# A change to a kernel

A Trainium2 kernel in raw Bass. Each change is traced through the code before it is run; then its result is given, and at the end why.

## The inputs

From the reference program:

~~~python
kernel_name = 'mk_macaron_d4_jaxref_r8_a52e1c'
~~~

The reference program's inputs, by name, type and shape:

~~~text
L0_attn_x: float32 [8, 256, 128]
L0_attn_w_qkv: float32 [128, 384]
L0_attn_w_out: float32 [128, 128]
L0_ffn_wqkv: float32 [2, 128, 1536]
L0_ffn_q_scale: float32 [2, 64]
L0_ffn_k_scale: float32 [2, 64]
L0_ffn_wo: float32 [2, 512, 128]
L0_ffn_ln_g: float32 [2, 128]
L0_ffn_ln_b: float32 [2, 128]
L0_ffn_w1: float32 [2, 128, 682]
L0_ffn_b1: float32 [2, 682]
L0_ffn_w2: float32 [2, 341, 128]
L0_ffn_b2: float32 [2, 128]
L1_attn_w_qkv: float32 [128, 384]
L1_attn_b_qkv: float32 [384]
L1_attn_w_out: float32 [128, 128]
L1_attn_b_out: float32 [128]
L1_ffn_W_fc: float32 [512, 128]
L1_ffn_W_proj: float32 [128, 512]
L2_attn_random_phases: float32 [128]
L2_attn_W_mag: float32 [128, 128]
L2_attn_b_mag: float32 [128]
L2_attn_W_q: float32 [128, 128]
L2_attn_b_q: float32 [128]
L2_attn_ln_g: float32 [512]
L2_attn_ln_b: float32 [512]
L2_attn_W1: float32 [256, 512]
L2_attn_b1: float32 [256]
L2_attn_W2: float32 [128, 256]
L2_attn_b2: float32 [128]
L2_ffn_W: float32 [128, 128]
L2_ffn_b: float32 [128]
L2_ffn_V_r: float32 [128, 32]
L2_ffn_C: float32 [128, 32]
L3_attn_gamma: float32 [128]
L3_attn_w_qkva: float32 [384, 128]
L3_ffn_ln1_g: float32 [128]
L3_ffn_ln1_b: float32 [128]
L3_ffn_ln2_g: float32 [128]
L3_ffn_ln2_b: float32 [128]
L3_ffn_mha_wq: float32 [2, 128, 16, 8]
L3_ffn_mha_bq: float32 [2, 16, 8]
L3_ffn_mha_wk: float32 [2, 128, 16, 8]
L3_ffn_mha_bk: float32 [2, 16, 8]
L3_ffn_mha_wv: float32 [2, 128, 16, 8]
L3_ffn_mha_bv: float32 [2, 16, 8]
L3_ffn_mha_wo: float32 [2, 16, 8, 128]
L3_ffn_mha_bo: float32 [2, 128]
L3_ffn_mha_rw: float32 [128, 2]
L3_ffn_mha_rb: float32 [2]
L3_ffn_ffn_rw: float32 [128, 8]
L3_ffn_ffn_rb: float32 [8]
L3_ffn_fw1: float32 [8, 128, 256]
L3_ffn_fw2: float32 [8, 256, 128]
~~~

## The kernel

This version passes the check below. Parts that the changes do not touch are left out, as marked.

~~~python
from contextlib import ExitStack
import numpy as np
import concourse.bass as bass
from concourse import mybir
F32 = mybir.dt.float32
BF16 = mybir.dt.bfloat16
U32 = mybir.dt.uint32
ALU = mybir.AluOpType
ACT = mybir.ActivationFunctionType
AXX = mybir.AxisListType.X
P = 128
BATCH, SEQ = 8, 256
TOKENS = BATCH * SEQ
CHUNK = 512
NCHUNK = TOKENS // CHUNK
PER = CHUNK // SEQ
# ... lines 17 to 64 left out
        self.sem, self.base = sem, base
# ... lines 66 to 69 left out
        self.eng, self.sem, self.n = eng, sem, 0
    def did(self, inst):
        inst.then_inc(self.sem, 1)
        self.n += 1
    def wait_ge(self):
        self.eng.wait_ge(self.sem, self.n)
# ... lines 76 to 85 left out
def seqs(ap, n=PER):
    return ap.rearrange("p (b s) -> p b s", b=n)
def table(ap, n=PER):
# ... lines 89 to 91 left out
class Kern:
    def __init__(self, nc, ctx, ins, out):
# ... lines 94 to 104 left out
        self.probs = self.sbuf("probs", [P, 16 * BATCH])
# ... lines 106 to 135 left out
    def C(self, name):
# ... lines 137 to 146 left out
    def sig(self, name, per):
        return self.k.flag(name, per)
    def wait_ge(self, eng, flag, n):
        if n > 0:
            eng.wait_ge(flag.sem, flag.at(n))
# ... lines 152 to 159 left out
    def sync(self, eng):
        pass
class Norm(Stage):
    def __init__(self, k, src, dst, eps, sq, sd, scale=None, shift=None):
        super().__init__(k, "norm")
        self.src, self.dst, self.eps, self.sq, self.sd, self.scale, self.shift = src, dst, eps, sq, sd, scale, shift
        self.centered, self.squared, self.summed = self.sig("centered", NCHUNK), self.sig("squared", NCHUNK), self.sig("summed", NCHUNK)
        self.logged, self.inverted = self.sig("logged", NCHUNK), self.sig("inverted", NCHUNK)
        self.done = self.sig("done", NCHUNK)
    def sig(self, name, per):
        return self.k.flag(f"norm_{name}", per)
    def wait_done(self, eng, c):
        self.wait_ge(eng, self.done, c + 1)
    def tensor(self, eng, src_ready=None):
        k, ps = self.k, self.k.ps
        for c in range(NCHUNK + 1):
            if c < NCHUNK:
                if src_ready is not None:
                    src_ready(eng, c)
                k.mm(ps[:, 2 * c, :], k.K("center"), self.src[:, chunk(c)]).then_inc(self.centered.sem, 1)
            if c > 0:
                self.wait_ge(eng, self.squared, c)
                k.mm(ps[:, 2 * c - 1, :], k.K("mean"), self.sq[:, chunk(c - 1)]).then_inc(self.summed.sem, 1)
    def scalar(self, eng):
        k, ps, S = self.k, self.k.ps, self.k.nc.scalar
        S.preload_act_table_set("natural_log_exp_and_others")
        for c in range(NCHUNK + 1):
            if c < NCHUNK:
                self.wait_ge(eng, self.centered, c + 1)
                S.activation(self.sq[:, chunk(c)], ps[:, 2 * c, :], ACT.Square).then_inc(self.squared.sem, 1)
            if c > 0:
                sd = self.sd[:, chunk(c - 1)]
                self.wait_ge(eng, self.summed, c)
                S.activation(sd, ps[:, 2 * c - 1, :], ACT.Ln, bias=k.C(self.eps)).then_inc(self.logged.sem, 1)
                self.wait_ge(eng, self.logged, c)
                S.activation(sd, sd, ACT.Exp, scale=-0.5).then_inc(self.inverted.sem, 1)
    def vector(self, eng, ch):
        k, ps, V = self.k, self.k.ps, self.k.nc.vector
        for c in range(NCHUNK):
            self.wait_ge(eng, self.inverted, c + 1)
            d = self.dst[:, chunk(c)]
            if self.scale is None:
                h = V.tensor_tensor(d, ps[:, 2 * c, :], self.sd[:, chunk(c)], ALU.mult)
            else:
                ch.did(V.scalar_tensor_tensor(d, ps[:, 2 * c, :], k.C(self.scale), self.sd[:, chunk(c)], ALU.mult, ALU.mult))
                ch.wait_ge()
                h = V.tensor_scalar(d, d, k.C(self.shift), None, ALU.add)
            h.then_inc(self.done.sem, 1)
def shift_scalar(S, src, dst, cs):
    return S.activation(dst[0:64, cs], src[0:64, cs], ACT.Copy)
def shift_vector(V, src, dst, cs):
    dv, sv = seqs(dst[64:P, cs]), seqs(src[64:P, cs])
    V.memset(dv[:, :, 0:1], 0.0)
    return V.tensor_copy(dv[:, :, 1:SEQ], sv[:, :, 0:SEQ - 1])
class L0Norm(Stage):
    def __init__(self, k):
        super().__init__(k, "l0_norm")
        self.norm = Norm(k, k.X, k.X0, "eps5", self.arena.take(TOKENS), self.arena.take(TOKENS))
    def tensor(self, eng, ch):
        self.norm.tensor(eng)
    def scalar(self, eng, ch):
        self.norm.scalar(eng)
    def vector(self, eng, ch):
        self.norm.vector(eng, ch)
class L0Attend(Stage):
    GROUPS, BLOCKS, TILES = 2 * BATCH, 8, 4
    def __init__(self, k, l):
        super().__init__(k, "l0_attend")
        a = self.arena
        self.l, self.w = l, f"L0f{l}"
        self.H = [a.take(CHUNK) for _ in range(2)]
        self.tabs = [a.take(2 * SEQ).rearrange("p (t s) -> p t s", t=2) for _ in range(4)]
        self.y = [a.take(self.BLOCKS * CHUNK).rearrange("p (i s) -> p i s", i=self.BLOCKS) for _ in range(2)]
        self.prod = [a.take(2 * CHUNK).rearrange("p (t s) -> p t s", t=2) for _ in range(3)]
        self.sq = [a.take(CHUNK) for _ in range(self.BLOCKS)]
        self.sums = self.sq[2]
        self.va = [a.take(3 * INNER).rearrange("p (x c) -> p x c", x=3) for _ in range(3)]
        self.prob = [a.take(4 * SEQ).rearrange("p (j t s) -> p j t s", j=4, t=2) for _ in range(2)]
        self.probT = [a.take(2 * SEQ).rearrange("p (j t s) -> p j t s", j=2, t=2) for _ in range(4)]
        self.oT = [a.take(4 * SEQ).rearrange("p (j s) -> p j s", j=4) for _ in range(2)]
        self.rn = [a.take(64).rearrange("p (x m) -> p x m", x=4) for _ in range(2)]
        self.mx, self.negm, self.total, self.rinv = ([a.take(8) for _ in range(2)] for _ in range(4))
        C, N, G = NCHUNK, self.BLOCKS * NCHUNK, self.GROUPS
# ... lines 243 to 249 stand in the diff
        self.exped, self.inverted, self.scaled, self.turned, self.turn_copied = (
            self.sig(n, 2 * G) for n in ("exped", "inverted", "scaled", "turned", "turn_copied"))
        self.summed, self.added = self.sig("summed", BATCH), self.sig("added", BATCH)
    def steps(self):
        for G in range(-4, self.GROUPS + 3):
            yield G, G // 4 + 1, G % 4
    def batch_at(self, G):
        return (G - 4) // 2 if G >= 4 and G % 2 == 0 else None
    def live(self, G):
        return 0 <= G < self.GROUPS
    def project(self, eng, c, i):
        k, n = self.k, self.BLOCKS * c + i
        if i == 0:
            self.wait_ge(eng, self.low_shifted, c + 1)
            self.wait_ge(eng, self.high_shifted, c + 1)
        if i < 2:
            self.wait_ge(eng, self.v_copied, self.TILES * c - 1 + i)
        else:
            self.wait_ge(eng, self.squared, n - 1)
            self.wait_ge(eng, self.rotated, n - 1)
        k.mm(k.ps[:, 4 + i % 2, :], k.wp(self.w, "qkv")[:, i * P:(i + 1) * P], self.H[c % 2]).then_inc(self.projected.sem, 1)
    def value(self, eng, c, m):
        k, at = self.k, m * P
        if m < 2:
            self.wait_ge(eng, self.squared, self.BLOCKS * c + 7 + m)
            self.wait_ge(eng, self.rotated, self.BLOCKS * c + 7 + m)
        else:
            self.wait_ge(eng, self.v_copied, self.TILES * c + m - 1)
        k.mm(k.ps[:, 4 + m % 2, :], self.H[c % 2][:, at:at + P], k.wp(self.w, "qkv")[:, 2 * INNER:3 * INNER]).then_inc(self.valued.sem, 1)
    def norm_sums(self, eng, c):
        k = self.k
        self.wait_ge(eng, self.squared, self.BLOCKS * (c + 1))
        self.wait_ge(eng, self.normed, 4 * c)
        for half in range(2):
            for m in range(4):
                o = k.mm(k.ps[32 * m:32 * m + 32, 7, :], k.K("headsum"), self.sq[2 * m + half], start=half == 0, stop=half == 1)
        o.then_inc(self.norm_summed.sem, 1)
    def score(self, eng, G):
        k, ps, mm = self.k, self.k.ps, self.k.mm
        b, g, at = G // 2, G % 2, G // 2 % PER * SEQ
        y = self.y[b // PER % 2]
        self.wait_ge(eng, self.placed, self.BLOCKS * (b // PER) + 4)
        self.wait_ge(eng, self.normed, G + 1)
        self.wait_ge(eng, self.exped, 2 * G)
        for j in range(4):
            mm(ps[:, j, 0:SEQ], k.ident_b[:], k.local, stop=False)
        for half in range(2):
            for j in range(4):
                rows = slice(32 * j, 32 * j + 32)
                mm(ps[:, j, 0:P], y[rows, 2 * g + half, at:at + P], y[rows, 4 + 2 * g + half, at:at + P], start=False, stop=half == 1)
        for half in range(2):
            for w in range(2):
                q0 = at + P + w * WINDOW
                for j in range(4):
                    rows = slice(32 * j, 32 * j + 32)
                    o = mm(ps[w * WINDOW:(w + 1) * WINDOW, j, P:SEQ], y[rows, 2 * g + half, q0:q0 + WINDOW], self.keys(y[rows, 4 + 2 * g + half, at:at + SEQ], w),
                           start=False, stop=half == 1)
        o.then_inc(self.scored.sem, 1)
    def keys(self, y, w):
        parts = y.rearrange("p (x s) -> p x s", s=WINDOW)
        return parts[:, 2:4] if w else parts[:, 2:0:-1]
    def turn(self, eng, q):
        k, G, p = self.k, q // 2, q % 2
        self.wait_ge(eng, self.scaled, q + 1)
        if p:
            self.wait_ge(eng, self.turn_copied, q)
        else:
            self.wait_ge(eng, self.o_copied, G)
        self.wait_ge(eng, self.added, (G - 1) // 2)
        for j in range(2):
            for t in range(2):
                o = k.nc.tensor.transpose(k.ps[:, 6, (2 * j + t) * P:(2 * j + t + 1) * P], self.prob[G % 2][:, 2 * p + j, t, :], k.K("ident"))
        o.then_inc(self.turned.sem, 1)
    def weigh(self, eng, G):
# ... lines 324 to 330 stand in the diff
            for x, (t, s0, n) in enumerate(((0, 0, P), (1, 0, WINDOW), (1, WINDOW, WINDOW))):
                for j in range(2):
                    h, at = 4 * g + 2 * p + j, p * SEQ + t * P + s0
                    o = mm(k.ps[L0_DIM * j:L0_DIM * (j + 1), 6, at:at + n], va[:, x, h * L0_DIM:(h + 1) * L0_DIM], pt[:, j, t, s0:s0 + n])
        o.then_inc(self.weighed.sem, 1)
    def sum_heads(self, eng, b):
        k = self.k
        self.wait_ge(eng, self.o_copied, min(2 * b + 3, self.GROUPS))
        for j in range(4):
            o = k.mm(k.ps[:, 6, 0:SEQ], k.wp(self.w, "wo")[:, j * P:(j + 1) * P], self.oT[b % 2][:, j, :], start=j == 0, stop=j == 3)
        o.then_inc(self.summed.sem, 1)
    def tensor(self, eng, ch):
        k, ps = self.k, self.k.ps
        if self.r < DEPTH:
            eng.wait_ge(k.loaded[self.w], 16)
        for G, c, r in self.steps():
            ahead = c < NCHUNK
            if self.live(G):
                self.score(eng, G)
            if self.batch_at(G) is not None:
                self.sum_heads(eng, self.batch_at(G))
            if r == 2 and ahead:
                self.norm_sums(eng, c)
            if ahead and r < 2:
                self.piece(eng, c, r, 0)
            if self.live(G - 1):
                self.turn(eng, 2 * G - 2)
            if ahead:
                self.piece(eng, c, r, r < 2)
            if ahead and r == 2:
                self.wait_ge(eng, self.norm_copied, c + 1)
                for x in range(4):
                    o = k.nc.tensor.transpose(ps[:, 7, x * P:(x + 1) * P], self.sums[:, x * P:(x + 1) * P], k.K("ident"))
                o.then_inc(self.columned.sem, 1)
            if ahead and r == 3:
                self.spread_norms(eng, c, 0)
            if self.live(G - 1):
                self.turn(eng, 2 * G - 1)
            if ahead:
                self.piece(eng, c, r, 2 if r < 2 else 1)
            if ahead and r == 3:
                self.spread_norms(eng, c, 1)
            if self.live(G - 1):
                self.weigh(eng, G - 1)
            if ahead and r < 2:
                self.piece(eng, c, r, 3)
    def spread_norms(self, eng, c, b):
        k = self.k
        self.wait_ge(eng, self.widened, PER * c + b + 1)
        self.wait_ge(eng, self.normed, 2 * (PER * c + b))
        for g in range(2):
            for t in range(2):
                at, wide = g * SEQ + t * P, (2 * t + g) * P
                o = k.nc.tensor.transpose(k.ps[:, 7, at:at + P], self.sq[b][:, wide:wide + P], k.K("ident"))
        o.then_inc(self.spread.sem, 1)
    def piece(self, eng, c, r, n):
        if r < 2:
            self.project(eng, c, 4 * r + n)
        else:
            self.value(eng, c, 2 * (r - 2) + n)
    def exps(self, eng, G, p):
        k, S = self.k, self.k.nc.scalar
        b, g = G // 2, G % 2
        rn = self.rn[b // PER % 2]
        if p == 0:
            self.wait_ge(eng, self.topped, G + 1)
        self.wait_ge(eng, self.turned, 2 * (G - 2) + p + 1)
        for j in (2 * p, 2 * p + 1):
            for t in range(2):
                at = 2 * j + t
                o = S.activation(self.prob[G % 2][:, j, t, :], k.ps[:, j, t * P:(t + 1) * P], ACT.Exp, bias=self.negm[G % 2][:, at:at + 1],
                                 scale=rn[:, 2 * (b % PER) + t, 4 * g + j:4 * g + j + 1], accum_out=self.total[G % 2][:, at:at + 1])
        o.then_inc(self.exped.sem, 1)
    def square(self, eng, c, i):
        n = self.BLOCKS * c + i
        self.wait_ge(eng, self.projected, n + 1)
        self.wait_ge(eng, self.norm_summed, c)
        self.wait_ge(eng, self.spread, PER * c)
        self.k.nc.scalar.activation(self.sq[i], self.k.ps[:, 4 + i % 2, :], ACT.Square).then_inc(self.squared.sem, 1)
    def shift_low(self, eng, c):
        self.wait_ge(eng, self.valued, self.TILES * (c - 1))
        shift_scalar(self.k.nc.scalar, self.k.X0[:, chunk(c)], self.H[c % 2], slice(0, CHUNK)).then_inc(self.low_shifted.sem, 1)
    def scalar(self, eng, ch):
        k, ps, S = self.k, self.k.ps, self.k.nc.scalar
        self.shift_low(eng, 0)
        for G, c, r in self.steps():
            ahead = c < NCHUNK
            if ahead and r == 2:
# ... lines 419 to 422 left out
            if ahead and r < 2:
# ... lines 424 to 427 left out
            if ahead and r == 2:
                self.wait_ge(eng, self.columned, c + 1)
                rows = ps[:, 7, :].rearrange("p (x m d) -> p x m d", x=4, m=4)[:, :, :, 0:4]
                S.activation(self.rn[c % 2].rearrange("p x (m d) -> p x m d", m=4), rows, ACT.Sqrt, bias=k.C("zero")).then_inc(self.rooted.sem, 1)
# ... lines 432 to 436 left out
            if ahead and r < 2:
# ... lines 438 to 441 left out
    def rotate(self, eng, c, i):
# ... lines 443 to 446 left out
        x = self.k.ps[:, 4 + i % 2, :].rearrange("p (b s) -> p b s", b=PER).unsqueeze(1).to_broadcast([P, 2, PER, SEQ])
        tab = self.tabs[2 * (i // 4) + i % 2].unsqueeze(2).to_broadcast([P, 2, PER, SEQ])
        self.k.nc.vector.tensor_tensor(self.prod[n % 3].rearrange("p t (b s) -> p t b s", b=PER), x, tab, ALU.mult).then_inc(self.rotated.sem, 1)
    def value_copy(self, eng, c, m):
        b = PER * c + m // 2
        self.wait_ge(eng, self.valued, self.TILES * c + m + 1)
        self.wait_ge(eng, self.weighed, 2 * (b - 2))
        self.k.nc.vector.tensor_copy(self.va[b % 3][:, 2 * (m % 2), :], self.k.ps[:, 4 + m % 2, :]).then_inc(self.v_copied.sem, 1)
# ... lines 455 to 462 left out
    def shift_high(self, eng, c):
        self.wait_ge(eng, self.valued, self.TILES * (c - 1))
# ... lines 465 to 468 left out
    def vector(self, eng, ch):
        k, ps, V, l = self.k, self.k.ps, self.k.nc.vector, self.l
        self.shift_high(eng, 0)
        for x, name in enumerate("qk"):
            cos, sin = k.K(f"cos_{name}"), k.K(f"sin_{name}")
            for half in range(2):
                tab, col = self.tabs[2 * x + half], k.C(f"L0_{name}s{l}_{half}")
                V.tensor_scalar(tab[:, 0, :], cos, col, None, ALU.mult)
                t = V.tensor_scalar(tab[:, 1, :], sin, col, -1.0 if half else 1.0, ALU.mult, ALU.mult)
        ch.did(t)
        ch.wait_ge()
        for G, c, r in self.steps():
            ahead = c < NCHUNK
            if self.live(G):
                b, g = G // 2, G % 2
                rq = self.rn[b // PER % 2][:, 2 * (b % PER):2 * (b % PER) + 2, 4 * g:4 * g + 4].rearrange("p t j -> p j t")
                self.wait_ge(eng, self.scored, G + 1)
                ch.did(V.tensor_reduce(self.mx[G % 2], ps[:, 0:4, 0:SEQ].rearrange("p j (t s) -> p j t s", t=2), AXX, ALU.max))
                ch.wait_ge()
                V.scalar_tensor_tensor(self.negm[G % 2].rearrange("p (j t) -> p j t", t=2), self.mx[G % 2].rearrange("p (j t) -> p j t", t=2), -1.0, rq,
                                       ALU.mult, ALU.mult).then_inc(self.topped.sem, 1)
            b = self.batch_at(G)
            if b is not None:
                bs = slice(b * SEQ, (b + 1) * SEQ)
                self.wait_ge(eng, self.summed, b + 1)
                V.tensor_tensor(k.X0[:, bs], k.X0[:, bs], ps[:, 6, 0:SEQ], ALU.add).then_inc(self.added.sem, 1)
            if ahead and r < 2:
                self.read_piece(eng, c, r, 0)
            if self.live(G - 1):
                self.turn_copy(eng, 2 * G - 2)
            if ahead:
                self.read_piece(eng, c, r, r < 2)
            if self.live(G):
                self.invert(eng, ch, 2 * G)
            if ahead and r == 3:
                self.norm_keys(eng, c, 0)
            if self.live(G - 1):
                self.turn_copy(eng, 2 * G - 1)
            if ahead:
                self.read_piece(eng, c, r, 2 if r < 2 else 1)
            if self.live(G):
                self.invert(eng, ch, 2 * G + 1)
            if ahead and r < 2:
                self.read_piece(eng, c, r, 3)
            if ahead and r == 3:
                self.norm_keys(eng, c, 1)
            if ahead and r == 2:
                rn = self.rn[c % 2].rearrange("p x m -> p (x m)")
                self.wait_ge(eng, self.rooted, c + 1)
                ch.did(V.tensor_scalar(rn, rn, 1e-12, None, ALU.max))
                ch.wait_ge()
                V.reciprocal(rn, rn).then_inc(self.rn_ready.sem, 1)
            if r == 3 and c + 1 < NCHUNK:
                self.shift_high(eng, c + 1)
        self.wait_ge(eng, self.rn_ready, NCHUNK)
    def norm_keys(self, eng, c, b):
        for g in range(2):
            kb = self.y[c % 2][:, 4 + 2 * g:6 + 2 * g, b * SEQ:(b + 1) * SEQ]
            self.wait_ge(eng, self.spread, PER * c + b + 1)
            self.wait_ge(eng, self.placed, self.BLOCKS * (c + 1))
            sp = self.k.ps[:, 7, g * SEQ:(g + 1) * SEQ].unsqueeze(1).to_broadcast([P, 2, SEQ])
            self.k.nc.vector.tensor_tensor(kb, kb, sp, ALU.mult).then_inc(self.normed.sem, 1)
    def read_piece(self, eng, c, r, n):
        if r < 2:
            self.rotate(eng, c, 4 * r + n)
        else:
            self.value_copy(eng, c, 2 * (r - 2) + n)
    def place(self, eng, z):
        G, c, i = self.k.nc.gpsimd, z // 4, 2 * (z % 4)
        first, second = self.prod[(2 * z) % 3], self.prod[(2 * z + 1) % 3]
        y = self.y[c % 2]
        self.wait_ge(eng, self.rotated, 2 * z + 2)
        self.wait_ge(eng, self.scored, 4 * (c - 1))
        G.tensor_tensor(y[:, i, :], first[:, 0, :], second[:, 1, :], ALU.add).then_inc(self.placed.sem, 1)
        G.tensor_tensor(y[:, i + 1, :], second[:, 0, :], first[:, 1, :], ALU.add).then_inc(self.placed.sem, 1)
    def scale(self, eng, q):
        G, p = q // 2, q % 2
        pr = self.prob[G % 2][:, 2 * p:2 * p + 2].rearrange("p j t s -> p (j t) s")
        rinv = self.rinv[G % 2][:, 4 * p:4 * p + 4].unsqueeze(2).to_broadcast([P, 4, P])
        self.wait_ge(eng, self.inverted, q + 1)
        self.k.nc.gpsimd.tensor_tensor(pr, pr, rinv, ALU.mult).then_inc(self.scaled.sem, 1)
    def widen(self, eng, c, b):
        self.wait_ge(eng, self.rn_ready, c + 1)
        self.wait_ge(eng, self.norm_summed, c + 1)
# ... lines 553 to 566 stand in the diff
            if ahead and r == 3:
                self.widen(eng, c, 0)
                self.widen(eng, c, 1)
            if ahead and r < 2:
                self.place(eng, 4 * c + 2 * r)
            if self.live(G):
                self.scale(eng, 2 * G)
            if ahead and r < 2:
# ... lines 575 to 582 stand in the diff
        a = self.arena
        self.l, self.w, self.last = l, f"L0f{l}", last
        self.H2, self.N2 = a.take(TOKENS), a.take(TOKENS)
        self.norm = Norm(k, self.H2, self.N2, "eps5", a.take(TOKENS), a.take(TOKENS), f"L0_lg{l}", f"L0_lb{l}")
        self.g = [a.take(CHUNK) for _ in range(2)]
        self.hh = [a.take(3 * CHUNK) for _ in range(2)]
        self.low_shifted, self.high_shifted = self.sig("low_shifted", NCHUNK), self.sig("high_shifted", NCHUNK)
        self.up, self.gelued, self.gated = (self.sig(n, 3 * NCHUNK) for n in ("up", "gelued", "gated"))
        self.down, self.added = self.sig("down", NCHUNK), self.sig("added", NCHUNK)
    def tensor(self, eng, ch):
        k, ps, mm = self.k, self.k.ps, self.k.mm
        w1, w2 = k.wp(self.w, "w1"), k.wp(self.w, "w2")
        def src_ready(eng, c):
            self.wait_ge(eng, self.low_shifted, c + 1)
            self.wait_ge(eng, self.high_shifted, c + 1)
        self.norm.tensor(eng, src_ready)
        for c in range(NCHUNK):
            for j, (at, n) in enumerate(HID_BLOCKS):
                a = 2 * (j % 2)
                u = 3 * c + j
                if j == 0:
                    self.norm.wait_done(eng, max(c, 1))
                self.wait_ge(eng, self.gated, (u, u - 2, u - 1)[j])
                mm(ps[0:n, a, :], w1[:, at:at + n], self.N2[:, chunk(c)])
                mm(ps[0:n, a + 1, :], w1[:, HID + at:HID + at + n], self.N2[:, chunk(c)]).then_inc(self.up.sem, 1)
            ob = 4 + c % 2
            self.wait_ge(eng, self.gated, 3 * (c + 1))
            if c < 2:
                self.norm.wait_done(eng, 2)
            self.wait_ge(eng, self.added, c - 1)
            for j, (at, n) in enumerate(HID_BLOCKS):
                m = mm(ps[:, ob, :], w2[0:n, j * P:(j + 1) * P], self.hh[c % 2][0:n, j * CHUNK:(j + 1) * CHUNK], start=j == 0, stop=j == 2)
            m.then_inc(self.down.sem, 1)
    def scalar(self, eng, ch):
        k, ps, S = self.k, self.k.ps, self.k.nc.scalar
        for c in range(NCHUNK):
            shift_scalar(S, k.X0, self.H2, chunk(c)).then_inc(self.low_shifted.sem, 1)
        self.norm.scalar(eng)
        for c in range(NCHUNK):
            for j, (at, n) in enumerate(HID_BLOCKS):
                u = 3 * c + j
                self.wait_ge(eng, self.up, u + 1)
                self.wait_ge(eng, self.gated, (u, u - 2, u - 1)[j])
                S.activation(self.g[j % 2][0:n, :], ps[0:n, 2 * (j % 2) + 1, :], ACT.Gelu,
                             bias=k.C(f"L0_b1{self.l}_{3 + j}")[0:n, :]).then_inc(self.gelued.sem, 1)
    def vector(self, eng, ch):
        k, ps, V = self.k, self.k.ps, self.k.nc.vector
        for c in range(NCHUNK):
            shift_vector(V, k.X0, self.H2, chunk(c)).then_inc(self.high_shifted.sem, 1)
        self.norm.vector(eng, ch)
        for c in range(NCHUNK):
            cs = chunk(c)
            self.wait_ge(eng, self.down, c - 1)
            for j, (at, n) in enumerate(HID_BLOCKS):
                self.wait_ge(eng, self.gelued, 3 * c + j + 1)
                V.scalar_tensor_tensor(self.hh[c % 2][0:n, j * CHUNK:(j + 1) * CHUNK], ps[0:n, 2 * (j % 2), :],
                                       k.C(f"L0_b1{self.l}_{j}")[0:n, :], self.g[j % 2][0:n, :], ALU.add, ALU.mult).then_inc(self.gated.sem, 1)
            self.wait_ge(eng, self.down, c + 1)
            x = V.scalar_tensor_tensor(k.X0[:, cs], ps[:, 4 + c % 2, :], k.C(f"L0_b2{self.l}"), k.X0[:, cs], ALU.add, ALU.add)
            x.then_inc(self.added.sem, 1)
            if self.last:
                self.wait_ge(eng, self.added, c + 1)
                V.scalar_tensor_tensor(k.X[:, cs], k.X0[:, cs], 0.5, k.X[:, cs], ALU.mult, ALU.add)
class L0Scan(Stage):
    def __init__(self, k):
        super().__init__(k, "l0_scan")
        a = self.arena
        self.h = a.take(TOKENS)
        self.norm = Norm(k, k.X, self.h, "eps5", a.take(TOKENS), a.take(TOKENS))
        self.fold = a.take(8 * P)
        self.k1, self.kv, self.cum, self.t2, self.keep = (a.take(TOKENS) for _ in range(5))
        self.folded, self.fold_copied = self.sig("folded", 1), self.sig("fold_copied", 1)
        self.projected, self.copied = self.sig("projected", 3 * NCHUNK), self.sig("copied", 2 * NCHUNK)
        self.keyed, self.added = self.sig("keyed", 2 * NCHUNK), self.sig("added", NCHUNK)
        self.weighed, self.out, self.done = self.sig("weighed", 2 * NCHUNK), self.sig("out", NCHUNK), self.sig("done", NCHUNK)
    def tensor(self, eng, ch):
        k, ps, mm = self.k, self.k.ps, self.k.mm
        self.norm.tensor(eng)
        if self.r == 0:
            eng.wait_ge(k.loaded["L0a"], 16)
# ... lines 663 to 696 left out
    def vector(self, eng, ch):
# ... lines 698 to 701 left out
        ch.did(V.memset(seqs(self.keep, BATCH)[:, :, 0:1], 0.0))
# ... lines 703 to 781 left out
class SmallHeads(Stage):
    PAIRS, QUADS, LAG = HEADS // 2, HEADS // 4, 25
    STACKS, ROWS = STACKS, KD * len(SLOTS)
    def __init__(self, k, name, group, tag, members, causal):
        super().__init__(k, name)
        a = self.arena
        self.group, self.tag, self.members, self.units, self.causal = group, tag, members, BATCH * members, causal
# ... lines 789 to 797 left out
        self.va = [a.take(2 * HEADS * 3 * (KD + 1)).rearrange("p (n d) -> p n d", n=2 * HEADS) for _ in range(3)]
# ... lines 799 to 809 left out
        U, H = self.units, HEADS
        self.cleared, self.opened = self.sig("cleared", 1), self.sig("opened", 1)
        self.projected, self.biased, self.low = (self.sig(n, U) for n in ("projected", "biased", "low"))
        self.valued, self.v_copied = self.sig("valued", U), self.sig("v_copied", U)
# ... lines 814 to 819 left out
        self.summed, self.added = self.sig("summed", BATCH), self.sig("added", BATCH)
# ... lines 821 to 841 left out
    def heads_tensor(self, eng):
        k_, ps, mm, T, U = self.k, self.k.ps, self.k.mm, self.k.nc.tensor, self.units
        for s, k, i in self.steps():
# ... lines 845 to 847 left out
            if i == 0 and self.is_unit(u):
                self.wait_ge(eng, self.biased, u)
                self.wait_ge(eng, self.v_copied, k)
# ... lines 851 to 855 left out
                for y, name in enumerate(("wq", "wk")):
                    o = mm(ps[:, 7, y * SEQ:(y + 1) * SEQ], k_.wp(self.group, name)[:, ms], self.h[:, bs])
                o.then_inc(self.projected.sem, 1)
            u = k - 1
            if i == 3 and self.is_unit(u):
# ... lines 861 to 864 left out
                for t in range(2):
                    o = mm(ps[0:PARTS * HEADS, 7, t * P:(t + 1) * P], self.mx_parts[u % 2][:, 2 * t:2 * t + 2].rearrange("p e a g -> p (e a g)"), k_.ident_b[:])
                o.then_inc(self.mx_turned.sem, 1)
            u = k - 3
            if i == 5 and self.is_unit(u):
                self.wait_ge(eng, self.raw_copied, u + 1)
                self.wait_ge(eng, self.mx_copied, min(k, U))
                self.wait_ge(eng, self.v_copied, min(k, U))
                self.wait_out(eng, k - 4)
                for t in range(2):
                    for c in range(2):
                        o = T.transpose(ps[:, 7, (2 * t + c) * P:(2 * t + c + 1) * P], self.raw[:, c * SEQ + t * P:c * SEQ + (t + 1) * P], k_.K("ident"))
                o.then_inc(self.turned.sem, 1)
            if i == 7 and self.is_unit(k):
# ... lines 879 to 882 left out
                for t in range(2):
                    o = mm(ps[:, 7, t * P:(t + 1) * P], self.h[:, b0 + t * P:b0 + (t + 1) * P], k_.wp(self.group, "wv")[:, ms])
                o.then_inc(self.valued.sem, 1)
            if i == 9 and self.is_unit(u):
                self.wait_ge(eng, self.scaled, u + 1)
                self.wait_ge(eng, self.v_copied, min(k + 1, U))
                for t in range(2):
                    o = T.transpose(ps[:, 7, t * P:(t + 1) * P], self.ctx[:, t * P:(t + 1) * P], k_.K("ident"))
# ... lines 891 to 919 left out
            if w is not None:
# ... lines 921 to 924 left out
                if x == 0:
                    self.wait_ge(eng, self.v_copied, u + 1)
                    self.wait_ge(eng, self.raw_copied, u)
                c, j = x // 2, x % 2
                for t, (st, cnt, at) in enumerate(((0, SEQ, 0), (SEQ - self.n1, self.n1, SEQ))):
                    for f in range(4):
                        h = 4 * x + f
                        v = self.va[u % 3][:, t * HEADS + h, (KD + 1) * (1 - j):(KD + 1) * (3 - j)]
# ... lines 933 to 935 left out
    def heads_scalar(self, eng):
        k_, ps, S = self.k, self.k.ps, self.k.nc.scalar
        for s, k, i in self.steps():
# ... lines 939 to 941 left out
            if i == 0 and self.is_unit(u):
                self.wait_ge(eng, self.projected, u + 1)
                self.wait_ge(eng, self.low, u - 1)
                for y, name in enumerate("qk"):
                    o = S.activation(self.qk[u % 2][:, y, :], ps[:, 7, y * SEQ:(y + 1) * SEQ], ACT.Identity, bias=k_.C(f"{name}{self.tag}_{u % self.members}"))
# ... lines 947 to 954 left out
            if i == 7 and self.is_unit(k):
# ... lines 956 to 960 left out
                self.values_scalar(k).then_inc(self.v_copied.sem, 1)
# ... lines 962 to 1004 left out
    def heads_gpsimd(self, eng, ch):
        G, U = self.k.nc.gpsimd, self.units
# ... lines 1007 to 1042 left out
    def sync(self, eng):
        U = self.units
        for k in range(-2, U + 1):
            u = k - 1
            if self.is_unit(u):
                st, stacked = self.q[u % self.STACKS], self.mx_stacked[u % self.STACKS]
                self.wait_ge(eng, self.mx_copied, u + 1)
                for e in range(2):
                    row, at = 64 * e + self.ROWS, e * PARTS * self.PAIRS
                    eng.dma_start(st[row:row + PARTS], self.mx_rows[u % 2][at:at + PARTS * self.PAIRS, :]).then_inc(stacked.sem, 16)
            u = k + 2
            if self.is_unit(u):
                i, turn = u % self.STACKS, u // self.STACKS
                scratch, out, stacked = self.k.scratch[i], self.parts_out[i], self.stacked[i]
                self.wait_ge(eng, self.low, u + 1)
                if turn:
                    eng.wait_ge(stacked.sem, stacked.at(16 * self.loads * turn))
                eng.dma_start(scratch[0:2 * PARTS].rearrange("a p s -> p a s"), self.parts).then_inc(out.sem, 16)
                eng.wait_ge(out.sem, out.at(16 * (turn + 1)))
                if u == 2:
                    self.last_norm.wait_done(eng, 3)
                    self.wait_prepared(eng)
                if u == 0 and self.r == 0:
                    eng.wait_ge(self.k.minus_stored, 16 * self.STACKS)
                self.wait_ge(eng, self.shifted, self.PAIRS * (u - 3))
                rows = scratch.rearrange("a (r e g) s -> e (a r) (g s)", g=self.PAIRS, e=2)
                to = self.stacks[i].rearrange("p x g s -> p x (g s)")
                for slot, n, apart in RUNS:
                    for e in range(2):
                        row = 64 * e + KD * slot
                        pair = rows[e, 0:2 * apart].rearrange("(x r) c -> r x c", x=2)
                        eng.dma_start(to[row:row + n], pair[0:n]).then_inc(stacked.sem, 16)
# ... lines 1075 to 1084 left out
    def clear_values(self, eng, ch):
        G = self.k.nc.gpsimd
        for v in self.va:
            ch.did(G.memset(v, 0.0))
        ch.wait_ge()
        for v in self.va:
# ... lines 1091 to 1094 left out
class L1Attend(SmallHeads):
# ... lines 1096 to 1115 left out
    def values_scalar(self, u):
        return self.k.nc.scalar.activation(self.va[u % 3][:, :, KD + 1:2 * KD + 1], self.k.ps[:, 7, 0:2 * P].rearrange("p (n d) -> p n d", d=KD), ACT.Copy)
    def context_scalar(self, eng, u):
        self.wait_ge(eng, self.summed, u - 1)
        self.k.nc.scalar.activation(self.ctxT[u % 2], self.k.ps[:, 7, 0:SEQ], ACT.Identity, bias=self.k.C("vL1_0")).then_inc(self.ctx_copied.sem, 1)
    def out_tensor(self, b):
        self.k.mm(self.k.ps[:, 7, 0:SEQ], self.k.wp("L1a", "wo"), self.ctxT[b % 2]).then_inc(self.summed.sem, 1)
    def out_vector(self, b):
        X = self.k.X[:, b * SEQ:(b + 1) * SEQ]
        self.k.nc.vector.scalar_tensor_tensor(X, self.k.ps[:, 7, 0:SEQ], self.k.C("L1_bo"), X, ALU.add, ALU.add).then_inc(self.added.sem, 1)
class L2Ffn(Stage):
# ... lines 1127 to 1146 left out
    def scalar(self, eng, ch):
        k, ps, S = self.k, self.k.ps, self.k.nc.scalar
        ch.did(S.mul(self.half_b, k.C("L2_b"), 0.5))
# ... lines 1150 to 1168 left out
class L2Attend(Stage):
    def __init__(self, k):
# ... lines 1171 to 1182 left out
        N = NCHUNK
        self.biased_sum, self.bias_ready, self.w1_ready = self.sig("biased_sum", 1), self.sig("bias_ready", 1), self.sig("w1_ready", 1)
        self.reduced, self.sined = self.sig("reduced", 2 * (N + 1)), self.sig("sined", 2 * (N + 1))
        (self.projected, self.sigmoided, self.biased, self.accumulated, self.am_rooted, self.weighted, self.retrieved, self.mean_sum, self.meaned,
         self.summed, self.rooted, self.inverted, self.spread, self.normalized, self.down, self.added) = (self.sig(x, N) for x in (
             "projected", "sigmoided", "biased", "accumulated", "am_rooted", "weighted", "retrieved", "mean_sum", "meaned",
             "summed", "rooted", "inverted", "spread", "normalized", "down", "added"))
# ... lines 1190 to 1198 left out
    def tensor(self, eng, ch):
# ... lines 1200 to 1204 left out
        for o in range(2):
            for i in range(4):
                m = mm(ps[:, 7, o:o + 1], k.wp("L2", "w1T")[:, i * FF + o * P:i * FF + (o + 1) * P], k.C(f"L2_lb{i}"), start=i == 0, stop=i == 3)
        m.then_inc(self.biased_sum.sem, 1)
        self.project(eng, 0)
        for n in range(NCHUNK + 1):
# ... lines 1211 to 1223 left out
            self.wait_ge(eng, self.rooted, c)
# ... lines 1225 to 1247 left out
    def scalar(self, eng, ch):
# ... lines 1249 to 1255 left out
        for n in range(NCHUNK + 1):
            c = n - 1
            ctx = self.ctxb[c % 2]
            if n < NCHUNK:
                self.wait_ge(eng, self.projected, n + 1)
                self.wait_ge(eng, self.accumulated, n)
                S.activation(self.mag, ps[:, 0, :], ACT.Sigmoid, bias=k.C("bmag")).then_inc(self.sigmoided.sem, 1)
# ... lines 1263 to 1266 left out
            if n < NCHUNK:
                self.wait_ge(eng, self.accumulated, n + 1)
                S.activation(self.am, self.am, ACT.Sqrt, bias=k.C("eps8")).then_inc(self.am_rooted.sem, 1)
            if c >= 0:
# ... lines 1271 to 1276 left out
                S.activation(self.dev[0:4, :], ps[0:4, 3, 0:P], ACT.Sqrt, bias=k.C("eps5")[0:4, :], scale=0.25).then_inc(self.rooted.sem, 1)
# ... lines 1278 to 1285 left out
    def vector(self, eng, ch):
# ... lines 1287 to 1309 left out
        ch.did(V.tensor_scalar(self.phi, k.K("pos"), k.C("ph"), None, ALU.mult))
# ... lines 1311 to 1316 left out
        for i in range(4):
            m = V.tensor_scalar(self.w1[:, i, :], k.wp("L2", "w1T")[:, i * FF:(i + 1) * FF], k.C(f"L2_lg{i}"), None, ALU.mult)
        m.then_inc(self.w1_ready.sem, 1)
        self.wait_ge(eng, self.biased_sum, 1)
        for o in range(2):
            m = TT(self.bias1[:, o:o + 1], ps[:, 7, o:o + 1], k.C(f"L2_b1_{o}"), ALU.add)
        m.then_inc(self.bias_ready.sem, 1)
        self.wait_ge(eng, self.sined, 2)
        for n in range(NCHUNK + 1):
# ... lines 1326 to 1328 left out
            if live:
                self.wait_ge(eng, self.projected, n + 1)
                V.tensor_scalar(self.pq, ps[:, 1, :], k.C("bq"), None, ALU.add).then_inc(self.biased.sem, 1)
# ... lines 1332 to 1354 left out
            if c >= 0:
                self.wait_ge(eng, self.rooted, c + 1)
# ... lines 1357 to 1375 left out
            if c >= 0:
                self.wait_ge(eng, self.down, c + 1)
                V.scalar_tensor_tensor(self.total, ps[:, 6, :], k.C("L2_b2"), oc, ALU.add, ALU.add).then_inc(self.added.sem, 1)
# ... lines 1379 to 1389 left out
class L3Scan(Stage):
    def __init__(self, k):
# ... lines 1392 to 1397 left out
        N = NCHUNK
        (self.squared, self.summed, self.rooted, self.scaled, self.projected, self.gated, self.copied, self.opened, self.held) = (self.sig(x, N) for x in (
            "squared", "summed", "rooted", "scaled", "projected", "gated", "copied", "opened", "held"))
    def tensor(self, eng, ch):
# ... lines 1402 to 1404 left out
        for c in range(NCHUNK):
            b = 3 * (c % 2)
            self.wait_ge(eng, self.squared, c + 1)
            self.wait_ge(eng, self.rooted, c)
# ... lines 1409 to 1415 left out
    def scalar(self, eng, ch):
        k, ps, S = self.k, self.k.ps, self.k.nc.scalar
        self.norm.scalar(eng)
        for c in range(NCHUNK):
# ... lines 1420 to 1423 left out
            S.activation(self.sd[:, cs], ps[:, 7, :], ACT.Sqrt, scale=float(P), bias=k.C("zero")).then_inc(self.rooted.sem, 1)
# ... lines 1425 to 1427 left out
    def vector(self, eng, ch):
# ... lines 1429 to 1431 left out
        ch.did(V.tensor_scalar(self.wg, k.wp("L3a", "qkvaT"), k.C("gamma"), float(np.float32(np.sqrt(P))), ALU.mult, ALU.mult))
        self.norm.vector(eng, ch)
        for c in range(NCHUNK):
            cs = chunk(c)
            h, sd = self.h[:, cs], self.sd[:, cs]
            self.wait_ge(eng, self.rooted, c + 1)
# ... lines 1438 to 1453 left out
class Router:
# ... lines 1455 to 1457 left out
    def tensor(self, eng):
# ... lines 1459 to 1462 left out
        for i in range(self.e):
            m = k.mm(k.ps[:, 7, i * BATCH:(i + 1) * BATCH], self.rep[:, i, :], self.mean)
# ... lines 1465 to 1468 left out
    def vector(self, eng, ch):
# ... lines 1470 to 1473 left out
        ch.did(V.tensor_reduce(self.mean, seqs(self.n, BATCH), AXX, ALU.add))
# ... lines 1475 to 1478 left out
        ch.did(V.tensor_tensor(v, k.ps[:, 7, 0:e * BATCH].rearrange("p (e b) -> p b e", e=e),
                               k.wp("L3m", "rb")[:, self.lo:self.lo + e].unsqueeze(1).to_broadcast([P, BATCH, e]), ALU.add))
# ... lines 1481 to 1483 left out
        V.tensor_tensor(v, v, mx.unsqueeze(2).to_broadcast([P, BATCH, e]), ALU.subtract).then_inc(self.shifted.sem, 1)
# ... lines 1485 to 1489 left out
        ch.did(V.tensor_tensor(v, v, mx.unsqueeze(2).to_broadcast([P, BATCH, e]), ALU.mult))
        ch.wait_ge()
class L3Attend(SmallHeads):
    def __init__(self, k):
# ... lines 1494 to 1499 left out
        mean, small, self.bop = (a.take(BATCH) for _ in range(3))
        self.bvp = a.take(M * BATCH)
        self.mp = k.probs[:, 0:M * BATCH]
# ... lines 1503 to 1522 left out
    def vector(self, eng, ch):
# ... lines 1524 to 1529 left out
        ch.did(V.tensor_scalar(self.bop, mpv[:, :, 0:1].rearrange("p b e -> p (b e)"), k.C("bo0"), None, ALU.mult))
        ch.wait_ge()
        V.scalar_tensor_tensor(self.bop, mpv[:, :, 1:2].rearrange("p b e -> p (b e)"), k.C("bo1"), self.bop, ALU.mult, ALU.add)
        for m in range(M_EXPERTS):
            o = V.tensor_scalar(self.bvp.rearrange("p (b e) -> p b e", e=M_EXPERTS)[:, :, m:m + 1], mpv[:, :, m:m + 1], k.C(f"vL3_{m}"), None, ALU.mult)
# ... lines 1535 to 1540 left out
    def values_scalar(self, u):
        return self.k.nc.scalar.activation(self.va[u % 3][:, :, KD + 1:2 * KD + 1], self.k.ps[:, 7, 0:2 * P].rearrange("p (n d) -> p n d", d=KD),
# ... lines 1543 to 1554 left out
class L3Experts(Stage):
    def __init__(self, k):
# ... lines 1557 to 1562 left out
        mean, self.small = (a.take(BATCH) for _ in range(2))
        self.ep = k.probs[:, 0:EXPERTS * BATCH]
        self.router = Router(self, self.n2, M_EXPERTS, EXPERTS, self.ep, rep, mean, self.small)
        self.gt, self.eq = (a.take(BATCH * EXPERTS * EXPERTS).rearrange("p (b e f) -> p b e f", b=BATCH, e=EXPERTS) for _ in range(2))
        self.rank, self.pick = a.take(BATCH * EXPERTS), a.take(BATCH * EXPERTS)
        self.rowf, self.gates = a.take(TOP_K * BATCH), a.take(TOP_K * BATCH)
        self.row_no = a.take(TOP_K * BATCH).bitcast(U32)
        self.chosen = [a.take(EXPERT_N) for _ in range(TOP_K * BATCH)]
        self.hb = [a.take(2 * SEQ) for _ in range(3)]
        N = TOP_K * BATCH
        self.rows_ready = self.sig("rows_ready", 1)
        self.up, self.gelued, self.gated, self.down = (self.sig(x, N) for x in ("up", "gelued", "gated", "down"))
        self.added = self.sig("added", BATCH)
        self.arrived = [k.flag(f"expert_arrived{n}", 16) for n in range(N)]
    def tensor(self, eng, ch):
# ... lines 1578 to 1581 left out
        N = TOP_K * BATCH
# ... lines 1583 to 1599 left out
    def scalar(self, eng, ch):
# ... lines 1601 to 1603 left out
        for n in range(TOP_K * BATCH):
# ... lines 1605 to 1607 left out
    def vector(self, eng, ch):
        k, ps, V = self.k, self.k.ps, self.k.nc.vector
        E, N = EXPERTS, TOP_K * BATCH
# ... lines 1611 to 1616 left out
        for b in range(BATCH):
# ... lines 1618 to 1634 left out
        ch.did(TT(pv, pv, self.small.unsqueeze(2).to_broadcast([P, BATCH, E]), ALU.mult))
        ch.wait_ge()
        pick = self.pick.rearrange("p (b e) -> p b e", e=E)
        for x in range(TOP_K):
            for what, result in ((k.K("expert_row").unsqueeze(1).to_broadcast([P, BATCH, E]), self.rowf), (pv, self.gates)):
                ch.did(V.scalar_tensor_tensor(pick, rv, float(x), what, ALU.is_equal, ALU.mult))
                ch.wait_ge()
                ch.did(V.tensor_reduce(result[:, x * BATCH:(x + 1) * BATCH], pick, AXX, ALU.add))
                ch.wait_ge()
        ch.did(V.tensor_scalar(self.rowf, self.rowf, k.C("partition"), None, ALU.add))
        ch.wait_ge()
        V.tensor_copy(self.row_no, self.rowf).then_inc(self.rows_ready.sem, 1)
        for n in range(N + 2):
            if n < N:
                b, x = n // TOP_K, n % TOP_K
                self.wait_ge(eng, self.gelued, n + 1)
                V.tensor_scalar(self.hb[n % 3], self.hb[n % 3], self.gates[:, x * BATCH + b:x * BATCH + b + 1], None, ALU.mult).then_inc(self.gated.sem, 1)
# ... lines 1652 to 1659 left out
    def gpsimd(self, eng, ch):
        G = self.k.nc.gpsimd
        self.wait_ge(eng, self.rows_ready, 1)
        for n in range(TOP_K * BATCH):
            b, x = n // TOP_K, n % TOP_K
            rows = self.row_no[:, x * BATCH + b:x * BATCH + b + 1]
# ... lines 1666 to 1873 left out
def kernel(**inputs):
# ... lines 1875 to 1882 left out
    return r.results[0]["out"].T.reshape(BATCH, SEQ, P)
~~~

## The check

Each version is built for the chip and then run in the instruction-level simulator with its race detector on. The run must end, and the outputs must be finite and agree with the reference within bounds. A version can fail by a data race, a semaphore race, a deadlock, NaN or inf, wrong values, a read of memory that it has not written, or a refusal by the build. The simulator fills memory that was never written with NaN and refuses most reads of bytes that still belong to an earlier tile. The race detector takes semaphore waits and drains, with what follows from them, as order. Queue order serves between TensorE's matmuls and transposes, except in the row-tile case below; on another engine it does not order a compute instruction's write after an earlier compute instruction's read, whatever the distance. It also counts as data races, when nothing orders them, two engines on one PSUM bank and 32-partition quadrant, reads included; two matmuls from different row tiles of one tiling mode into one bank and quadrant; and two Pool instructions in which different Q7 cores both read or both write the same 16 partitions, the cores being counted from each operand's start partition. A wait on an engine's compute instruction covers its earlier compute instructions. Most reads of SBUF or PSUM bytes last written under another tensor's name are refused, padding included.

## Change 1, to the kernel above

~~~diff
--- before.py
+++ after.py
@@ -243,7 +243,7 @@
         self.low_shifted, self.high_shifted = self.sig("low_shifted", C), self.sig("high_shifted", C)
         self.projected, self.squared, self.rotated, self.placed = (self.sig(n, N) for n in ("projected", "squared", "rotated", "placed"))
         self.norm_summed, self.norm_copied, self.columned = (self.sig(n, C) for n in ("norm_summed", "norm_copied", "columned"))
-        self.rooted, self.rn_ready, self.mixed = (self.sig(n, k_) for n, k_ in (("rooted", C), ("rn_ready", C), ("mixed", BATCH)))
+        self.rooted, self.rn_ready, self.mixed = (self.sig(n, k_) for n, k_ in (("rooted", C), ("rn_ready", C), ("mixed", 32 * BATCH)))
         self.widened, self.spread, self.normed = self.sig("widened", BATCH), self.sig("spread", BATCH), self.sig("normed", G)
         self.valued, self.v_copied = self.sig("valued", self.TILES * C), self.sig("v_copied", self.TILES * C)
         self.scored, self.topped, self.weighed, self.o_copied = (self.sig(n, G) for n in ("scored", "topped", "weighed", "o_copied"))
@@ -324,7 +324,7 @@
         k, mm = self.k, self.k.mm
         b, g = G // 2, G % 2
         self.wait_ge(eng, self.turn_copied, 2 * G + 2)
-        self.wait_ge(eng, self.mixed, b + 1)
+        self.wait_ge(eng, self.mixed, 32 * (b + 1))
         va = self.va[b % 3]
         for p in range(2):
             pt = self.probT[(2 * G + p) % 4]
@@ -553,14 +553,14 @@
         wide = self.sq[b].rearrange("p (t h d) -> p t h d", t=2, d=32)
         rk = self.rn[c % 2][:, 2 * b:2 * b + 2, 8:16].unsqueeze(3).to_broadcast([P, 2, 8, 32])
         self.k.nc.gpsimd.tensor_copy(wide, rk).then_inc(self.widened.sem, 1)
-    def mix(self, eng, ch, c, m):
-        b = PER * c + m
-        va = self.va[b % 3]
-        self.wait_ge(eng, self.v_copied, self.TILES * c + 2 * m + 2)
-        ch.did(self.k.nc.gpsimd.tensor_copy(va[0:64, 1, :], va[0:64, 2, :]))
-        ch.wait_ge()
-        self.k.nc.gpsimd.tensor_copy(va[64:P, 1, :], va[64:P, 0, :]).then_inc(self.mixed.sem, 1)
-        self.wait_ge(eng, self.mixed, b + 1)
+    def sync(self, eng):
+        for b in range(BATCH):
+            va = self.va[b % 3]
+            self.wait_ge(eng, self.v_copied, 2 * b + 2)
+            self.wait_ge(eng, self.mixed, 32 * b)
+            eng.dma_start(va[0:64, 1, :], va[0:64, 2, :]).then_inc(self.mixed.sem, 16)
+            eng.dma_start(va[64:P, 1, :], va[64:P, 0, :]).then_inc(self.mixed.sem, 16)
+        self.wait_ge(eng, self.mixed, 32 * BATCH)
     def gpsimd(self, eng, ch):
         for G, c, r in self.steps():
             ahead = c < NCHUNK
@@ -575,8 +575,6 @@
                 self.place(eng, 4 * c + 2 * r + 1)
             if self.live(G):
                 self.scale(eng, 2 * G + 1)
-            if ahead and r >= 2:
-                self.mix(eng, ch, c, r - 2)
 class L0Glu(Stage):
     def __init__(self, k, l, last):
         super().__init__(k, "l0_glu")
~~~

### Trace

1. The diff in order.
   - Hunk 1: flag `mixed` grows from `BATCH` (8) to `32 * BATCH` (256) counts per stage.
   - Hunk 2: `weigh` on TensorE waits `mixed` at `32 * (b + 1)` instead of `b + 1`.
   - Hunk 3: `mix` on GpSimd goes, with its `ch` chain step and its closing `mixed` wait. A `sync` method takes its place, with two SBUF to SBUF DMAs per batch on the SP queue into `va[b % 3]`, slot 1, each adding 16.
   - Hunk 4: the `mix` call at `r >= 2` goes from the GpSimd loop.

2. Values. The old copies were `va[0:64, 1] <- va[0:64, 2]` and `va[64:P, 1] <- va[64:P, 0]`; the DMAs name the same slices in the same direction. `weigh` reads `va[:, x, ...]` with x = 1 for `s0 = 0, n = WINDOW` as before. The numbers match.

3. Legality. Both sides are SBUF views of one `va` tensor, so there is no cast; there is no transpose or accumulate either. The partition step is dim 0 and the last dim is contiguous over `INNER`. The Trainium skill's DMA page lets SP issue plain copies and rules out PSUM for DMA. With 64 partitions, k is 16 and each engine has a handful of descriptors, far under 65,535. `Stage` has `def sync(self, eng): pass`, and `SmallHeads.sync(self, eng)` has the same signature, so the override is shaped to be called. The calling line is left out.

4. Is the DMA source written before it is read? `value_copy` writes slot `2 * (m % 2)` of batch `PER * c + m // 2`, with four tiles per chunk. Batch 0 comes from tiles 0 and 1 (counts 1, 2), batch 3 from chunk 1 tiles 2 and 3 (counts 7, 8), batch 7 from counts 15, 16. The new wait is `2 * b + 2`: 2, 8, 16. The removed wait was `TILES * c + 2 * m + 2`, which for b = 2c + m is the same number. All 128 rows of slots 0 and 2 have landed, under the same tensor.

5. Does slot 1 still have a reader when the DMA overwrites it? Batch 3 reuses `va[0]`. `value_copy` for batch 3 waits `weighed` at `2 * (3 - 2)` = 2, so groups 0 and 1, which are batch 0, have finished reading. SP waits on those copies, and the order carries through. For b = 7 the wait is 10, covering groups 8 and 9 of batch 4, the former owner of `va[1]`. The DMA write follows the last matmul read.

6. Can VectorE overwrite slots 0 and 2 while a DMA is still reading them? Batch 3's copies need `weighed` 2. `weigh` for group 0 waits `mixed` at 32, the completion of both DMAs of batch 0. So the reads end first. The same chain closes b = 4 (wait 4, groups 2 and 3, `mixed` 64).

7. Can a `mixed` wait be met by the wrong increments? The DMA page warns that two DMAs in flight on one semaphore can fill each other's counts. Here batch b is issued only after `self.wait_ge(eng, self.mixed, 32 * b)`. With b = 0 that is skipped because n is 0; with b = 1 it is 32; with b = 7 it is 224. At most two DMAs are therefore in flight, totalling exactly 32, and every wait stands at a multiple of 32. Thus 32(b + 1) needs all sixteen parts of both. No wait asks for the intermediate 16. The closing wait at 256 empties the queue before the stage's SP work ends, so a later layer's DMAs cannot mix with these. The flag's per-stage size of 256 matches eight times 32; the flag class itself is left out, but `flag.at(n)` is used in the same way for DMA counts in `SmallHeads.sync`.

8. Deadlock? SP needs `v_copied`; VectorE's batch b copies need `weighed` 2(b - 2), and thus `mixed` up to batch b - 3. Batches 0 to 2 need nothing from `weighed`. Group 0's `weigh` comes at step G = 1, while batch 0's copies are issued in chunk 0, r = 2, at G = -2. Nothing in the chain points backwards. GpSimd now waits for less than before, which cannot add a cycle.

9. What did the removed GpSimd waits order besides the copies? They let GpSimd and TensorE see earlier GpSimd work as finished, so the remaining Pool hazards need their own closing.
   - `place` writes `y[c % 2]`: it waits `scored` at 4(c - 1), covering the groups of chunk c - 2; `score` itself waited `placed` and `normed`, so earlier writes of those blocks are covered too.
   - `widen` writes `sq[b]`: it waits `norm_summed` at c + 1, and `square` waited `spread` at PER * c, which follows the earlier `widen` through `widened`.
   - `rn[c % 2]` is rewritten for c + 2 only after `columned`, thus after `squared` and `spread` at 2(c + 2), past the `widen` read of chunk c.
   - `scale` rewrites `prob[G % 2]`: `exps` waits `turned` for G - 2, and `turn` waits `scaled`; `inverted` then returns the order to Pool.
   - `rotate`'s wait before overwriting `prod` is left out; it guards against `place`, which is unchanged.

10. Pool core overlap: the removed copies included one starting at partition 64, whose cores are counted differently. The remaining printed Pool instructions in this stage start at partition 0, so the removal opens no core conflict.

11. Stage edges. At entry the arena bytes of slot 1 may have belonged to an earlier stage. The first DMA follows VectorE's first two `v_copied`, the same edge the old Pool copy had; VectorE's own history covers its earlier accesses and those it waited for. The stage-joining lines are left out. At exit, the last DMA precedes `weigh` for batch 7, then `o_copied`, `sum_heads` and VectorE's `added`; a successor writing the arena after those follows the DMA.

12. Weighing. The riskiest new access is the DMA write of slot 1 in a ring of three buffers, closed by `self.wait_ge(eng, self.v_copied, 2 * b + 2)` together with `value_copy`'s `weighed` wait. The shared-semaphore concern is closed by the wait at `32 * b`. No fault remains in the printed lines; the residue is the unprinted stage joins and SP's other duties. The forecast is a pass.

Verdict before the run: it passes the check (chance of passing: 88 in 100).

### Result

The version passed the check. It also gave the right result on a Trainium2 chip.

## Why change 1 passed

A near version failed with a semaphore race:

~~~text
SemaphoreRace: PE (I-924) waits for semaphore $138 mixed >= 32, which can be met by SP (I-73) (incremented it to 16), SP (I-74) (incremented it to 32) and also by SP (I-76) (incremented it to 48), SP (I-77) (incremented it to 64): on hardware the wait may pass after either.
~~~

From that version to this one:

~~~diff
--- before.py
+++ after.py
@@ -558,6 +558,8 @@
             va = self.va[b % 3]
             self.wait_ge(eng, self.v_copied, 2 * b + 2)
+            self.wait_ge(eng, self.mixed, 32 * b)
             eng.dma_start(va[0:64, 1, :], va[0:64, 2, :]).then_inc(self.mixed.sem, 16)
             eng.dma_start(va[64:P, 1, :], va[64:P, 0, :]).then_inc(self.mixed.sem, 16)
+        self.wait_ge(eng, self.mixed, 32 * BATCH)
     def gpsimd(self, eng, ch):
         for G, c, r in self.steps():
~~~

Moving the two half copies from GpSimd to DMAs puts two transfers per batch on one semaphore, `mixed`. It could most easily have broken at `weigh`, which waits `32 * (b + 1)` on TensorE. The Trainium skill's DMA page says each engine a DMA uses adds its part as its data lands, and that two DMAs in flight on one semaphore can fill each other's counts.

In this version `self.wait_ge(eng, self.mixed, 32 * b)` stands before each pair, so batch b's DMAs are issued only once all earlier increments have landed. At most 32 can then be outstanding, and 32(b + 1) needs both DMAs of batch b.

The near version lacked that line and the closing wait. Its message shows the result: the PE wait for `mixed >= 32` could be met by SP I-73 and I-74, and also by I-76 and I-77, likely the next batch's pair. Their `v_copied` wait does not hold them behind the first pair, because `value_copy` for batches 0 to 2 waits nothing on `weighed`. Of the two differing lines, the one in the loop answers this message; what the closing wait alone prevents was not run.

The data side holds through `v_copied` at `2 * b + 2` and `value_copy`'s `weighed` wait.

The trace in hindsight. Step 7 decided it: it found that only one pair can be in flight and that every wait is a multiple of 32. The near version's message confirms that concern.

Step 10 holds: the printed Pool instructions left in this stage, in `place`, `scale` and `widen`, all start at partition 0 by their slices.

Step 9 left `rotate`'s wait to left-out lines, and steps 3 and 11 rested on the unseen `sync` caller and stage joins. The passing run settles those for the checker; the chip run gave the right result.

To carry over. When several DMAs add to one semaphore across iterations, check that each batch is issued only after the earlier batches' full count, or after the waits for that count, so a wait for the batch total cannot be met by the next batch's parts.
